# Start-up statistics of the first unit shared between the vector and scalar engines: per-piece batch statistics, their aggregation and the handover into the group sums

A Trainium2 kernel in raw Bass, reviewed for correctness before it was run.

## The reference

~~~python
import numpy as np
import jax
import jax.numpy as jnp
def _softmax(x, axis=-1):
    return jax.nn.softmax(x, axis=axis)
def _gelu(x):
    return jax.nn.gelu(x, approximate=True)
def _silu(x):
    return jax.nn.silu(x)
def _sigmoid(x):
    return jax.nn.sigmoid(x)
def _layernorm(x, axis=-1, eps=1e-5):
    m = jnp.mean(x, axis=axis, keepdims=True)
    v = jnp.var(x, axis=axis, keepdims=True)
    return (x - m) / jnp.sqrt(v + eps)
def _scatter_add(tgt, idx, src, axis=0):
    return tgt.at[idx].add(src)
def _segment_sum(src, seg, n):
    return jax.ops.segment_sum(src, seg, n)
kernel_name = 'mk_conv_preact_d1_conv_nchw384_272142'
def setup_inputs(seed: int = 0):
    np.random.seed(seed)
    _w = jnp.asarray
    def _rec_inputs():
        import jax
        import jax.numpy as jnp
        _gk = jax.random.key(seed)
        x = -4.65e-05 + 0.9999 * jax.random.normal(jax.random.fold_in(_gk, 1), (32, 384, 64, 64), jnp.float32)
        return x
    x = _rec_inputs()
    def _L0_conv_setup():
        import jax, jax.numpy as jnp
        import numpy as np
        H, W = (64, 64)
        STRIDE = 16
        NUM_Y = (H - STRIDE) // STRIDE * 2 + 1
        NUM_X = (W - STRIDE) // STRIDE * 2 + 1
        NUM_POS = NUM_Y * NUM_X - 1
        CHAN_PER_POS = 8
        C = NUM_POS * CHAN_PER_POS
        B = 32
        K = 3
        SIGMA = 0.5
        def _init_offset():
            offs = []
            for ih in range(-(NUM_Y // 2), NUM_Y // 2 + 1):
                for iw in range(-(NUM_X // 2), NUM_X // 2 + 1):
                    if ih == 0 and iw == 0:
                        continue
                    offs.append([iw * STRIDE, ih * STRIDE])
            return np.asarray(offs, dtype=np.float32)
        def _displace(x, off_int):
            xg = x.reshape(B, NUM_POS, CHAN_PER_POS, H, W)
            ox, oy = (off_int[:, 0], off_int[:, 1])
            ys = jnp.arange(H)[None, :] - oy[:, None]
            xs = jnp.arange(W)[None, :] - ox[:, None]
            vy = (ys >= 0) & (ys < H)
            vx = (xs >= 0) & (xs < W)
            ysc = jnp.clip(ys, 0, H - 1)
            xsc = jnp.clip(xs, 0, W - 1)
            g = jnp.take_along_axis(xg, ysc[None, :, None, :, None], axis=3)
            g = jnp.take_along_axis(g, xsc[None, :, None, None, :], axis=4)
            mask = (vy[:, :, None] & vx[:, None, :])[None, :, None, :, :]
            return jnp.where(mask, g, 0.0).reshape(B, C, H, W)
        key = jax.random.key(seed)
        k1, k2 = jax.random.split(key)
        inp = jax.random.normal(k1, (B, C, H, W), dtype=jnp.float32)
        offset = jnp.asarray(_init_offset()) + jax.random.uniform(k2, (NUM_POS, 2), minval=-0.45, maxval=0.45, dtype=jnp.float32)
        return {'inp': inp, 'offset': offset}
    _L0_conv_all = _L0_conv_setup()
    _L0_conv_in = {k: v for k, v in _L0_conv_all.items() if k in ('offset', )}
    del _L0_conv_all
    return {
        "x": x,
        "L0_conv_offset": _L0_conv_in["offset"],
    }
def reference(x, L0_conv_offset):
    import jax
    import jax.numpy as jnp
    def _L0_conv_ref(inp, offset):
        import jax, jax.numpy as jnp
        import numpy as np
        H, W = (64, 64)
        STRIDE = 16
        NUM_Y = (H - STRIDE) // STRIDE * 2 + 1
        NUM_X = (W - STRIDE) // STRIDE * 2 + 1
        NUM_POS = NUM_Y * NUM_X - 1
        CHAN_PER_POS = 8
        C = NUM_POS * CHAN_PER_POS
        B = 32
        K = 3
        SIGMA = 0.5
        def _init_offset():
            offs = []
            for ih in range(-(NUM_Y // 2), NUM_Y // 2 + 1):
                for iw in range(-(NUM_X // 2), NUM_X // 2 + 1):
                    if ih == 0 and iw == 0:
                        continue
                    offs.append([iw * STRIDE, ih * STRIDE])
            return np.asarray(offs, dtype=np.float32)
        def _displace(x, off_int):
            xg = x.reshape(B, NUM_POS, CHAN_PER_POS, H, W)
            ox, oy = (off_int[:, 0], off_int[:, 1])
            ys = jnp.arange(H)[None, :] - oy[:, None]
            xs = jnp.arange(W)[None, :] - ox[:, None]
            vy = (ys >= 0) & (ys < H)
            vx = (xs >= 0) & (xs < W)
            ysc = jnp.clip(ys, 0, H - 1)
            xsc = jnp.clip(xs, 0, W - 1)
            g = jnp.take_along_axis(xg, ysc[None, :, None, :, None], axis=3)
            g = jnp.take_along_axis(g, xsc[None, :, None, None, :], axis=4)
            mask = (vy[:, :, None] & vx[:, None, :])[None, :, None, :, :]
            return jnp.where(mask, g, 0.0).reshape(B, C, H, W)
        off_round = jax.lax.stop_gradient(jnp.round(offset))
        out = _displace(inp, off_round.astype(jnp.int32))
        frac = offset - off_round
        coords = jnp.arange(K, dtype=jnp.float32) - float(K // 2)
        field_x = jnp.broadcast_to(coords[None, :], (K, K))
        field_y = jnp.broadcast_to(coords[:, None], (K, K))
        dx = field_x[None] + frac[:, None, None, 0]
        dy = field_y[None] + frac[:, None, None, 1]
        kern = jnp.exp(-(dx * dx + dy * dy) / (2.0 * SIGMA ** 2))
        kern = kern / jnp.sum(kern, axis=(1, 2), keepdims=True)
        kern = jnp.repeat(kern[:, None, :, :], CHAN_PER_POS, axis=1)
        kern = kern.reshape(C, 1, K, K)
        out = jax.lax.conv_general_dilated(out, kern, window_strides=(1, 1), padding=[(K // 2, K // 2), (K // 2, K // 2)], dimension_numbers=('NCHW', 'OIHW', 'NCHW'), feature_group_count=C)
        return out
    def _gn(v, G=32, eps=1e-5):
        B_, C_, H_, W_ = v.shape
        g = v.reshape(B_, G, C_ // G, H_, W_)
        m = jnp.mean(g, axis=(2, 3, 4), keepdims=True)
        s = jnp.var(g, axis=(2, 3, 4), keepdims=True)
        return ((g - m) / jnp.sqrt(s + eps)).reshape(v.shape)
    def _ln_c(v, eps=1e-6):
        m = jnp.mean(v, axis=1, keepdims=True)
        s = jnp.var(v, axis=1, keepdims=True)
        return (v - m) / jnp.sqrt(s + eps)
    def _ln_t(v, eps=1e-5):
        m = jnp.mean(v, axis=-1, keepdims=True)
        s = jnp.var(v, axis=-1, keepdims=True)
        return (v - m) / jnp.sqrt(s + eps)
    def _to_tokens(v):
        B_, C_, H_, W_ = v.shape
        return v.reshape(B_, C_, H_ * W_).transpose(0, 2, 1)
    def _from_tokens(t, like):
        B_, C_, H_, W_ = like.shape
        return t.transpose(0, 2, 1).reshape(B_, C_, H_, W_)
    x = x + _L0_conv_ref(_gn(x), L0_conv_offset)
    return x
_drawn_inputs = setup_inputs
def setup_inputs(seed=0):
    import zlib
    import numpy as np
    out = dict(_drawn_inputs(seed))
    spreads = {}
    factors = {}
    for name, (base, spread) in spreads.items():
        noise = np.random.default_rng([zlib.crc32(name.encode()), seed]).standard_normal(out[name].shape)
        drawn = base * np.exp(spread * noise) if base else spread * noise
        out[name] = jnp.asarray(drawn.astype(out[name].dtype))
    for name, factor in factors.items():
        out[name] = (out[name] * factor).astype(out[name].dtype)
    return out
~~~

## The kernel before

This version passed the check below.

~~~python
from contextlib import ExitStack
import numpy as np
import concourse.bass as bass
from concourse import mybir
B, C, H, W = 32, 384, 64, 64
HW = H * W
STRIDE = 16
GRID = (H - STRIDE) // STRIDE * 2 + 1
POSITIONS = GRID * GRID - 1
CH = C // POSITIONS
GROUP = C // 32
BT = 128 // CH
CHUNKS = B // BT
UNIT = 3
UNITS = POSITIONS // UNIT
TILES = UNITS * UNIT
SLOTS = 8
ROUNDS = TILES // SLOTS
EPS = 1e-5
COL_TAPS = 3
SMALL = 7
MOVES = 1 + W + 2 + H
ROUND = 1.5 * 2.0 ** 23
FAR = 1000.0
PAIRS = [(j, k) for j in range(UNIT) for k in range(UNIT)
         if {(CH * j + c) // GROUP for c in range(CH)} & {(CH * k + c) // GROUP for c in range(CH)}]
def planned_offsets():
    n = GRID // 2
    return [(ix * STRIDE, iy * STRIDE) for iy in range(-n, n + 1) for ix in range(-n, n + 1) if ix or iy]
def positions_in_order():
    def area(unit):
        return sum((W - abs(x)) * (H - abs(y)) for x, y in planned_offsets()[UNIT * unit:UNIT * (unit + 1)])
    units = sorted(range(UNITS), key=area)
    small, large = units[:UNITS // 2], units[UNITS // 2:]
    large = large[:1] + large[:1:-1] + large[1:2]
    order = [unit for pair in zip(small, large) for unit in pair]
    order[-2:] = order[:-3:-1]
    return [UNIT * unit + j for unit in order for j in range(UNIT)]
def span(shift, size):
    return max(0, shift), size + min(0, shift)
def norm_shift_blur(nc, x, offset, planned, steps, masks, out):
    f32, i32, bf16 = mybir.dt.float32, mybir.dt.int32, mybir.dt.bfloat16
    ALU = mybir.AluOpType
    ACT = mybir.ActivationFunctionType
    AX = mybir.AxisListType
    ORDER = positions_in_order()
    PLAN = planned_offsets()
    NP = POSITIONS
    x_v = x.rearrange("b c y x -> b c (y x)")
    out_v = out.rearrange("b c y x -> b c (y x)")
    ctx = ExitStack()
    with ctx:
        def sb(name, shape, dt=f32):
            return ctx.enter_context(nc.sbuf_tensor(name, shape, dt))
        def sem(name):
            return ctx.enter_context(nc.semaphore(name))
        tiles = sb("tiles", [128, SLOTS, HW])
        normed = sb("normed", [128, 2, H + 2, W + 2])
        rowblur = sb("rowblur", [128, H, W + 2])
        mask = sb("mask", [128, len(PAIRS), 128])
        offs = sb("offs", [128, NP, 2])
        whole = sb("whole", [128, NP, 2])
        frac = sb("frac", [128, NP, 2])
        ratio = sb("ratio", [128, 2, NP, 2])
        tapsum = sb("tapsum", [128, NP, 2])
        middle = sb("middle", [128, NP])
        plan_sb = sb("plan_sb", [1, NP, 2])
        differs = sb("differs", [1, NP * 2])
        flag_f = sb("flag_f", [1, 1])
        flag = sb("flag", [1, 1], i32)
        offs_p = sb("offs_p", [NP, 2])
        steps_sb = sb("steps_sb", [NP, max(H, W)])
        target_f = sb("target_f", [NP, 2, max(H, W)])
        target = sb("target", [NP, 2, max(H, W)], i32)
        minus2 = sb("minus2", [128, 1])
        eps = sb("eps", [128, 1])
        nmean_p = sb("nmean_p", [128, 2, UNIT])
        m2_p = sb("m2_p", [128, 2, UNIT])
        nmean = sb("nmean", [128, UNIT])
        apart = sb("apart", [128, UNIT])
        apart2 = sb("apart2", [128, UNIT])
        var_p = sb("var_p", [128, UNIT])
        std = sb("std", [128, UNIT])
        rstd = sb("rstd", [128, UNIT])
        scale = sb("scale", [128, 2, UNIT])
        shift = sb("shift", [128, 2, UNIT])
        unread = sb("unread", [128, 2, HW], bf16)
        mean_ps = ctx.enter_context(nc.psum_tensor("mean_ps", [128, 512], f32))
        var_ps = ctx.enter_context(nc.psum_tensor("var_ps", [128, 512], f32))
        tables_in = sem("tables_in")
        masks_in = sem("masks_in")
        loaded = [sem(f"loaded{s}") for s in range(SLOTS)]
        stored = [sem(f"stored{s}") for s in range(SLOTS)]
        ready = sem("ready")
        exps = sem("exps")
        nmean_done = sem("nmean_done")
        m2_done = sem("m2_done")
        mean_summed = sem("mean_summed")
        var_summed = sem("var_summed")
        std_done = sem("std_done")
        small_done = sem("small_done")
        normed_done = sem("normed_done")
        edge_done = sem("edge_done")
        first_row_tap = sem("first_row_tap")
        half_free = sem("half_free")
        col_taps = sem("col_taps")
        moved = sem("moved")
        block = ctx.enter_context(nc.Block())
        FRAC_READY, ALL_READY = 6, 19
        @block.sync
        def _(sp):
            def load(chunk, k):
                c = CH * ORDER[k]
                sp.dma_start(tiles[:, k % SLOTS, :],
                             x_v[bass.ds(chunk * BT, BT), c:c + CH, :]).then_inc(loaded[k % SLOTS], 16)
            def store(chunk, k):
                c = CH * ORDER[k]
                sp.dma_start(out_v[bass.ds(chunk * BT, BT), c:c + CH, :],
                             tiles[:, k % SLOTS, :]).then_inc(stored[k % SLOTS], 16)
            def wait_stored(chunk, k):
                sp.wait_ge(stored[k % SLOTS], (chunk * ROUNDS + k // SLOTS + 1) * 16)
            for k in range(SLOTS):
                load(0, k)
                if k == 0:
                    sp.dma_start(offs[:], offset.unsqueeze(0).broadcast_to([128, NP, 2])).then_inc(tables_in, 16)
                    sp.dma_start(plan_sb[:], planned).then_inc(tables_in, 16)
                    sp.dma_start(offs_p[:], offset).then_inc(tables_in, 16)
                    sp.dma_start(steps_sb[:], steps).then_inc(tables_in, 16)
                    sp.dma_start(mask[:], masks).then_inc(masks_in, 16)
            with sp.Fori(0, CHUNKS) as chunk:
                for k in range(TILES):
                    sp.wait_ge(col_taps, 1 + (chunk * TILES + k + 1) * COL_TAPS)
                    store(chunk, k)
                    n = k - 1 + SLOTS
                    if k and n < TILES:
                        wait_stored(chunk, k - 1)
                        load(chunk, n)
                    elif k:
                        with sp.If(chunk < CHUNKS - 1):
                            wait_stored(chunk, k - 1)
                            load((chunk + 1).with_bounds(min_val=1, max_val=CHUNKS - 1), n - TILES)
                with sp.If(chunk < CHUNKS - 1):
                    wait_stored(chunk, TILES - 1)
                    load((chunk + 1).with_bounds(min_val=1, max_val=CHUNKS - 1), SLOTS - 1)
            for s in range(SLOTS):
                sp.wait_ge(stored[s], CHUNKS * ROUNDS * 16)
        @block.tensor
        def _(pe):
            pe.wait_ge(masks_in, 16)
            def sum_groups(ps, src):
                for k in range(UNIT):
                    from_ = [j for j, kk in PAIRS if kk == k]
                    for j in from_:
                        last = nc.tensor.matmul(ps[:, k:k + 1], mask[:, PAIRS.index((j, k)), :], src[:, j:j + 1],
                                                start=(j == from_[0]), stop=(j == from_[-1]))
                return last
            with pe.Fori(0, CHUNKS * UNITS, 2) as pair:
                for a in range(2):
                    pe.wait_ge(nmean_done, (pair + a + 1) * UNIT)
                    sum_groups(mean_ps, nmean_p[:, a, :]).then_inc(mean_summed, 1)
                    pe.wait_ge(small_done, (pair + a) * SMALL + 4)
                    sum_groups(var_ps, var_p).then_inc(var_summed, 1)
        @block.scalar
        def _(act):
            act.wait_ge(ready, FRAC_READY)
            nc.scalar.activation(ratio[:, 0], frac[:], ACT.Exp, bias=minus2[:, 0:1], scale=4.0).then_inc(exps, 1)
            nc.scalar.activation(ratio[:, 1], frac[:], ACT.Exp, bias=minus2[:, 0:1], scale=-4.0).then_inc(exps, 1)
            def mean_pass(chunk, k):
                i, j = divmod(k, UNIT)
                if k or not isinstance(chunk, int):
                    act.wait_ge(nmean_done, chunk * TILES + k)
                act.wait_ge(loaded[k % SLOTS], (chunk * ROUNDS + k // SLOTS + 1) * 16)
                nc.scalar.activation(unread[:, 0], tiles[:, k % SLOTS, :], ACT.Identity, scale=-1.0 / HW,
                                     accum_out=nmean_p[:, i % 2, j:j + 1]).then_inc(nmean_done, 1)
            def square_pass(chunk, k):
                i, j = divmod(k, UNIT)
                if k or not isinstance(chunk, int):
                    act.wait_ge(m2_done, chunk * TILES + k)
                act.wait_ge(nmean_done, chunk * TILES + k + 1)
                nc.scalar.activation(unread[:, 1], tiles[:, k % SLOTS, :], ACT.Square, bias=nmean_p[:, i % 2, j:j + 1],
                                     accum_out=m2_p[:, i % 2, j:j + 1]).then_inc(m2_done, 1)
            def root(chunk, i):
                act.wait_ge(var_summed, chunk * UNITS + i + 1)
                nc.scalar.activation(std[:], var_ps[:, 0:UNIT], ACT.Sqrt, bias=eps[:, 0:1],
                                     scale=1.0 / GROUP).then_inc(std_done, 1)
            def normalise(chunk, k, general):
                i, j = divmod(k, UNIT)
                if j == 0:
                    act.wait_ge(small_done, (chunk * UNITS + i + 1) * SMALL)
                act.wait_ge(half_free, chunk * TILES + k + 1)
                ox, oy = (0, 0) if general else PLAN[ORDER[k]]
                (xa, xb), (ya, yb) = span(ox, W), span(oy, H)
                image = tiles[:, k % SLOTS, :].rearrange("p (y x) -> p y x", x=W)
                nc.scalar.activation(normed[:, k % 2, 1 + ya:1 + yb, 1 + xa:1 + xb],
                                     image[:, ya - oy:yb - oy, xa - ox:xb - ox], ACT.Identity,
                                     bias=shift[:, i % 2, j:j + 1],
                                     scale=scale[:, i % 2, j:j + 1]).then_inc(normed_done, 1)
            def run(general):
                for k in range(UNIT):
                    mean_pass(0, k)
                    square_pass(0, k)
                root(0, 0)
                with act.Fori(0, CHUNKS) as chunk:
                    for k in range(TILES):
                        normalise(chunk, k, general)
                        if k + UNIT < TILES:
                            mean_pass(chunk, k + UNIT)
                            square_pass(chunk, k + UNIT)
                            if k % UNIT == UNIT - 1:
                                root(chunk, k // UNIT + 1)
                        else:
                            with act.If(chunk < CHUNKS - 1):
                                mean_pass(chunk + 1, k + UNIT - TILES)
                                square_pass(chunk + 1, k + UNIT - TILES)
                                if k == TILES - 1:
                                    root(chunk + 1, 0)
            act.wait_ge(ready, ALL_READY)
            off_plan = act.value_load(flag[0:1, 0:1], min_val=0, max_val=1)
            with act.If(off_plan < 1):
                run(False)
            with act.Else():
                run(True)
        @block.vector
        def _(dve):
            steps_done = [0]
            def step(ins):
                steps_done[0] += 1
                ins.then_inc(ready, 1)
                dve.wait_ge(ready, steps_done[0])
            for h in range(2):
                nc.vector.memset(normed[:, h, :, 0:W + 2:W + 1], 0.0).then_inc(half_free, 1)
            nc.vector.memset(rowblur[:, :, 0:W + 2:W + 1], 0.0).then_inc(col_taps, 1)
            step(nc.vector.memset(eps[:], EPS))
            step(nc.vector.memset(minus2[:], -2.0))
            dve.wait_ge(tables_in, 4 * 16)
            step(nc.vector.tensor_scalar(frac[:], offs[:], FAR, -FAR, ALU.min, ALU.max))
            step(nc.vector.tensor_scalar(whole[:], frac[:], ROUND, None, ALU.add))
            step(nc.vector.tensor_scalar(whole[:], whole[:], -ROUND, None, ALU.add))
            step(nc.vector.tensor_tensor(frac[:], frac[:], whole[:], ALU.subtract))
            step(nc.vector.tensor_scalar(offs_p[:], offs_p[:], FAR, -FAR, ALU.min, ALU.max))
            step(nc.vector.tensor_scalar(offs_p[:], offs_p[:], ROUND, None, ALU.add))
            step(nc.vector.tensor_scalar(offs_p[:], offs_p[:], -ROUND, None, ALU.add))
            for a in range(2):
                step(nc.vector.tensor_scalar(target_f[:, a, :], steps_sb[:], offs_p[:, a:a + 1], -1.0,
                                             ALU.add, ALU.max))
            for a in range(2):
                step(nc.vector.tensor_scalar(target[:, a, :], target_f[:, a, :], float((W, H)[a]), 1.0,
                                             ALU.min, ALU.add))
            step(nc.vector.tensor_tensor(differs[:], whole[0:1].rearrange("p n a -> p (n a)"),
                                         plan_sb[:].rearrange("p n a -> p (n a)"), ALU.not_equal))
            step(nc.vector.tensor_reduce(flag_f[:], differs[:], AX.X, ALU.max))
            step(nc.vector.tensor_copy(flag[:], flag_f[:]))
            dve.wait_ge(exps, 2)
            step(nc.vector.scalar_tensor_tensor(tapsum[:], ratio[:, 0], 1.0, ratio[:, 1], ALU.add, ALU.add))
            step(nc.vector.reciprocal(tapsum[:], tapsum[:]))
            step(nc.vector.tensor_tensor(middle[:], tapsum[:, :, 0], tapsum[:, :, 1], ALU.mult))
            assert steps_done[0] == ALL_READY
            def spread_of_unit(chunk, i):
                par, base = i % 2, (chunk * UNITS + i) * SMALL
                dve.wait_ge(mean_summed, chunk * UNITS + i + 1)
                nc.vector.tensor_scalar(nmean[:], mean_ps[:, 0:UNIT], 1.0 / GROUP, None,
                                        ALU.mult).then_inc(small_done, 1)
                dve.wait_ge(small_done, base + 1)
                nc.vector.tensor_tensor(apart[:], nmean[:], nmean_p[:, par, :], ALU.subtract).then_inc(small_done, 1)
                dve.wait_ge(small_done, base + 2)
                nc.vector.tensor_tensor(apart2[:], apart[:], apart[:], ALU.mult).then_inc(small_done, 1)
                dve.wait_ge(small_done, base + 3)
                dve.wait_ge(m2_done, (chunk * UNITS + i + 1) * UNIT)
                nc.vector.scalar_tensor_tensor(var_p[:], m2_p[:, par, :], 1.0 / HW, apart2[:],
                                               ALU.mult, ALU.add).then_inc(small_done, 1)
            def scale_of_unit(chunk, i):
                par, base, p = i % 2, (chunk * UNITS + i) * SMALL, ORDER[UNIT * i]
                dve.wait_ge(std_done, chunk * UNITS + i + 1)
                nc.vector.reciprocal(rstd[:], std[:]).then_inc(small_done, 1)
                dve.wait_ge(small_done, base + 5)
                nc.vector.tensor_tensor(scale[:, par, :], rstd[:], middle[:, p:p + UNIT],
                                        ALU.mult).then_inc(small_done, 1)
                dve.wait_ge(small_done, base + 6)
                nc.vector.tensor_tensor(shift[:, par, :], scale[:, par, :], nmean[:],
                                        ALU.mult).then_inc(small_done, 1)
            def zero_edge(k):
                xa, xb = span(PLAN[ORDER[k]][0], W)
                ya, yb = span(PLAN[ORDER[k]][1], H)
                col = xa if xa > 0 else 1 + xb
                nc.vector.memset(normed[:, k % 2, 1 + ya:1 + yb, col:col + 1], 0.0).then_inc(edge_done, 1)
            def displace(chunk, k):
                g, t = normed[:, k % 2], rowblur
                base = (chunk * TILES + k) * MOVES
                p = ORDER[k]
                dve.wait_ge(col_taps, 1 + (chunk * TILES + k) * COL_TAPS)
                nc.vector.memset(t[:], 0.0).then_inc(moved, 1)
                with dve.Fori(0, W) as c:
                    to = dve.value_load(target[p:p + 1, 0, bass.ds(c, 1)], min_val=0, max_val=W + 1)
                    dve.wait_ge(moved, base + 1 + c)
                    nc.vector.tensor_scalar(t[:, :, bass.ds(to, 1)], g[:, 1:1 + H, bass.ds(c + 1, 1)], 1.0, None,
                                            ALU.mult).then_inc(moved, 1)
                dve.wait_ge(moved, base + 1 + W)
                nc.vector.memset(t[:, :, 0:W + 2:W + 1], 0.0).then_inc(moved, 1)
                nc.vector.memset(g[:], 0.0).then_inc(moved, 1)
                with dve.Fori(0, H) as r:
                    to = dve.value_load(target[p:p + 1, 1, bass.ds(r, 1)], min_val=0, max_val=H + 1)
                    dve.wait_ge(moved, base + 3 + W + r)
                    nc.vector.tensor_scalar(g[:, bass.ds(to, 1), :], t[:, bass.ds(r, 1), :], 1.0, None,
                                            ALU.mult).then_inc(moved, 1)
                dve.wait_ge(moved, base + MOVES)
            def row_taps(chunk, k, general):
                p, n = ORDER[k], chunk * TILES + k
                ox, oy = (0, 0) if general else PLAN[p]
                (xa, xb), (ya, yb) = span(ox, W), span(oy, H)
                dve.wait_ge(normed_done, n + 1)
                if general:
                    displace(chunk, k)
                else:
                    dve.wait_ge(edge_done, n + 1)
                g = normed[:, k % 2, 1 + ya:1 + yb]
                t = rowblur[:, ya:yb]
                dve.wait_ge(col_taps, 1 + n * COL_TAPS)
                near = 1 if xb == W else -1
                ea, eb = max(0, xa - 1), min(W, xb + 1)
                nc.vector.scalar_tensor_tensor(t[:, :, 1 + ea:1 + eb], g[:, :, 1 + ea + near:1 + eb + near],
                                               ratio[:, (near + 1) // 2, p, 0:1], g[:, :, 1 + ea:1 + eb],
                                               ALU.mult, ALU.add).then_inc(first_row_tap, 1)
                fa, fb = max(0, xa + near), min(W, xb + near)
                dve.wait_ge(first_row_tap, n + 1)
                nc.vector.scalar_tensor_tensor(t[:, :, 1 + fa:1 + fb], g[:, :, 1 + fa - near:1 + fb - near],
                                               ratio[:, (1 - near) // 2, p, 0:1], t[:, :, 1 + fa:1 + fb],
                                               ALU.mult, ALU.add).then_inc(half_free, 1)
                dve.wait_ge(half_free, n + 3)
            def column_tap(chunk, k, general, nth):
                p, n = ORDER[k], chunk * TILES + k
                ox, oy = (0, 0) if general else PLAN[p]
                (xa, xb), (ya, yb) = span(ox, W), span(oy, H)
                ea, eb = max(0, xa - 1), min(W, xb + 1)
                image = tiles[:, k % SLOTS, :].rearrange("p (y x) -> p y x", x=W)
                tap = (0, -1, 1)[nth]
                ra, rb = max(0, ya - tap), min(H, yb - tap)
                y = image[:, ra:rb, ea:eb]
                t = rowblur[:, ra + tap:rb + tap, 1 + ea:1 + eb]
                if nth:
                    dve.wait_ge(col_taps, 1 + n * COL_TAPS + nth)
                    ins = nc.vector.scalar_tensor_tensor(y, t, ratio[:, (tap + 1) // 2, p, 1:2], y, ALU.mult, ALU.add)
                else:
                    ins = nc.vector.tensor_tensor(y, t, y, ALU.add)
                ins.then_inc(col_taps, 1)
            def for_next_unit(chunk, k, do):
                i, j = divmod(k, UNIT)
                if j < UNIT - 1:
                    return
                if i + 1 < UNITS:
                    do(chunk, i + 1)
                else:
                    with dve.If(chunk < CHUNKS - 1):
                        do(chunk + 1, 0)
            def run(general):
                spread_of_unit(0, 0)
                scale_of_unit(0, 0)
                if not general:
                    zero_edge(0)
                with dve.Fori(0, CHUNKS) as chunk:
                    for k in range(TILES):
                        row_taps(chunk, k, general)
                        if not general:
                            zero_edge((k + 1) % TILES)
                        column_tap(chunk, k, general, 0)
                        for_next_unit(chunk, k, spread_of_unit)
                        column_tap(chunk, k, general, 1)
                        for_next_unit(chunk, k, scale_of_unit)
                        column_tap(chunk, k, general, 2)
            off_plan = dve.value_load(flag[0:1, 0:1], min_val=0, max_val=1)
            with dve.If(off_plan < 1):
                run(False)
            with dve.Else():
                run(True)
def kernel(x, L0_conv_offset):
    import concourse.bacc as bacc
    from concourse.bass_utils import run_bass_kernel_spmd as launch
    rows = np.arange(128)
    batch, ch = rows // CH, rows % CH
    masks = np.zeros((128, len(PAIRS), 128), np.float32)
    for n, (j, k) in enumerate(PAIRS):
        same = (CH * j + ch)[:, None] // GROUP == (CH * k + ch)[None, :] // GROUP
        masks[:, n, :] = same & (batch[:, None] == batch[None, :])
    arrays = {
        "x": np.ascontiguousarray(x),
        "offset": np.ascontiguousarray(L0_conv_offset),
        "planned": np.array([planned_offsets()], np.float32),
        "steps": np.tile(np.arange(max(H, W), dtype=np.float32), (POSITIONS, 1)),
        "masks": masks,
    }
    nc = bacc.Bacc("TRN2", target_bir_lowering=False, num_devices=1)
    args = [nc.dram_tensor(n, a.shape, mybir.dt.from_np(a.dtype), kind="ExternalInput").ap() for n, a in arrays.items()]
    out = nc.dram_tensor("out", (B, C, H, W), mybir.dt.float32, kind="ExternalOutput").ap()
    norm_shift_blur(nc, *args, out)
    return launch(nc, [arrays], core_ids=[0]).results[0]["out"]
~~~

## The change

Before the first chunk's loop can start, the scalar engine has to make a mean pass and a square pass over each of the first three tiles, while the vector engine waits. This version gives the third tile to the vector engine, which takes batch statistics over eight pieces of 512 elements and aggregates them into a mean and a variance. The scalar engine then writes the negated mean and the variance times `HW` into the columns of `nmean_p` and `m2_p` that its own passes would have filled. The semaphore counts and the rest of the pipeline stay as they were.

~~~diff
--- before.py
+++ after.py
@@ -19,8 +19,9 @@
 EPS = 1e-5
 COL_TAPS = 3
 SMALL = 7
 MOVES = 1 + W + 2 + H
+PIECE = 512
 ROUND = 1.5 * 2.0 ** 23
 FAR = 1000.0
 PAIRS = [(j, k) for j in range(UNIT) for k in range(UNIT)
          if {(CH * j + c) // GROUP for c in range(CH)} & {(CH * k + c) // GROUP for c in range(CH)}]
@@ -84,16 +85,19 @@
         rstd = sb("rstd", [128, UNIT])
         scale = sb("scale", [128, 2, UNIT])
         shift = sb("shift", [128, 2, UNIT])
         unread = sb("unread", [128, 2, HW], bf16)
+        pieces = sb("pieces", [128, HW // PIECE, 6])
+        whole_tile = sb("whole_tile", [128, 2])
         mean_ps = ctx.enter_context(nc.psum_tensor("mean_ps", [128, 512], f32))
         var_ps = ctx.enter_context(nc.psum_tensor("var_ps", [128, 512], f32))
         tables_in = sem("tables_in")
         masks_in = sem("masks_in")
         loaded = [sem(f"loaded{s}") for s in range(SLOTS)]
         stored = [sem(f"stored{s}") for s in range(SLOTS)]
         ready = sem("ready")
         exps = sem("exps")
+        pieces_done = sem("pieces_done")
         nmean_done = sem("nmean_done")
         m2_done = sem("m2_done")
         mean_summed = sem("mean_summed")
         var_summed = sem("var_summed")
@@ -178,8 +182,15 @@
                     act.wait_ge(m2_done, chunk * TILES + k)
                 act.wait_ge(nmean_done, chunk * TILES + k + 1)
                 nc.scalar.activation(unread[:, 1], tiles[:, k % SLOTS, :], ACT.Square, bias=nmean_p[:, i % 2, j:j + 1],
                                      accum_out=m2_p[:, i % 2, j:j + 1]).then_inc(m2_done, 1)
+            def take_over(k):
+                i, j = divmod(k, UNIT)
+                act.wait_ge(pieces_done, HW // PIECE + 1)
+                nc.scalar.activation(nmean_p[:, i % 2, j:j + 1], whole_tile[:, 0:1], ACT.Identity,
+                                     scale=-1.0).then_inc(nmean_done, 1)
+                nc.scalar.activation(m2_p[:, i % 2, j:j + 1], whole_tile[:, 1:2], ACT.Identity,
+                                     scale=float(HW)).then_inc(m2_done, 1)
             def root(chunk, i):
                 act.wait_ge(var_summed, chunk * UNITS + i + 1)
                 nc.scalar.activation(std[:], var_ps[:, 0:UNIT], ACT.Sqrt, bias=eps[:, 0:1],
                                      scale=1.0 / GROUP).then_inc(std_done, 1)
@@ -195,11 +206,12 @@
                                      image[:, ya - oy:yb - oy, xa - ox:xb - ox], ACT.Identity,
                                      bias=shift[:, i % 2, j:j + 1],
                                      scale=scale[:, i % 2, j:j + 1]).then_inc(normed_done, 1)
             def run(general):
-                for k in range(UNIT):
+                for k in range(UNIT - 1):
                     mean_pass(0, k)
                     square_pass(0, k)
+                take_over(UNIT - 1)
                 root(0, 0)
                 with act.Fori(0, CHUNKS) as chunk:
                     for k in range(TILES):
                         normalise(chunk, k, general)
@@ -365,8 +377,14 @@
                         for_next_unit(chunk, k, spread_of_unit)
                         column_tap(chunk, k, general, 1)
                         for_next_unit(chunk, k, scale_of_unit)
                         column_tap(chunk, k, general, 2)
+            tile = tiles[:, UNIT - 1, :].rearrange("p (n e) -> p n e", e=PIECE)
+            dve.wait_ge(loaded[UNIT - 1], 16)
+            for n in range(HW // PIECE):
+                nc.vector.bn_stats(pieces[:, n, :], tile[:, n, :]).then_inc(pieces_done, 1)
+            dve.wait_ge(pieces_done, HW // PIECE)
+            nc.vector.bn_aggr(whole_tile[:], pieces[:].rearrange("p n s -> p (n s)")).then_inc(pieces_done, 1)
             off_plan = dve.value_load(flag[0:1, 0:1], min_val=0, max_val=1)
             with dve.If(off_plan < 1):
                 run(False)
             with dve.Else():
~~~

## The check

The check is the build for the chip, then a run in the instruction-level simulator with its race detector on. The run must end, and the outputs must be finite and agree with the reference within bounds. The ways it can end:

A. it passes
B. a data race: two accesses to the same memory (SBUF, PSUM or DRAM) that nothing orders, a PSUM bank conflict among them
C. a semaphore race: a wait that different increments can meet, or an increment or clear that is not ordered with a wait and can change what the wait sees
D. deadlock or hang: instructions wait on each other for ever, whether the build finds the cycle, the simulator stops, or the run times out
E. NaN or inf turns up in an output or on the way
F. wrong values: finite, but they differ from the reference by more than the check allows
G. a read of memory that was never written or still holds another tile's data, or an access out of bounds
H. the build refuses the kernel: no space, an operand or instruction that the hardware rules do not allow, or a check of the builder such as low-precision accumulation
I. the chip stops the program with an error

## The review, before the run

Constants used below: CHUNKS 2, TILES 48, UNIT 3, UNITS 16, ROUNDS 6, HW 4096. There are therefore eight pieces.

**Tile in slot 2.** The first load is `load(0, 2)`. The vector engine waits with `dve.wait_ge(loaded[UNIT - 1], 16)` before `bn_stats`, and 16 is the full count of the only load issued to that slot so far. The scalar engine no longer waits for this load. Its `normalise(0, 2)` is ordered after it through the load, the vector engine's wait, `pieces_done` and `act.wait_ge(pieces_done, HW // PIECE + 1)`. The vector engine's later writes in `column_tap` follow its own reads, because it waits for `pieces_done` 8. The next load into the slot is tile 10, which waits for tile 2's store. Its consumer waits for `loaded[2]` at 32, which needs both loads.

**`pieces` and `whole_tile`.** The eight `bn_stats` write disjoint columns `pieces[:, n, :]`, so all 48 values are written. The read in `bn_aggr` follows a wait for 8. The Trainium skill's VectorE page warns that the pipeline drain does not make a same-engine read-after-write safe, and this wait covers that case. `bn_aggr` brings the count to 9. No other increment can reach 9, and both tensors are written once in the whole run. Only one of the two `run` branches executes `take_over`, and the same static 9 serves either.

**`nmean_done`.** Two mean passes and one handover give 3. The first wait of the tensor engine is `(pair + a + 1) * UNIT` = 3. Before the handover the scalar engine has already seen 2, through `square_pass(0, 1)`. The loop's first `mean_pass(0, 3)` waits for 3. Later totals are unchanged.

**`m2_done`.** Two square passes and one handover give 3. The handover does not wait for `m2_done` 2, so its increment can be queued behind that of `square_pass(0, 1)`. No wait for the value 2 remains. The next waits are for 3 (`spread_of_unit(0, 0)` and `square_pass(0, 3)`), which need all three increments.

**Shared columns and scratch.** `take_over(2)` writes only column 2 of parity 0. A square pass in flight uses column 1, so the bytes are disjoint. The handover does not touch `unread`. The next writes of `unread` wait for 3 on their semaphores and so follow the passes over tile 1.

**Deadlock.** The vector engine reaches the new block after its 19 `ready` steps, which need only the tables and the two exponentials. It then needs only a preloaded tile. The scalar engine's wait for 9 depends on nothing that it still has to produce. The tensor engine follows.

**Values.** `mean_pass` leaves minus the mean, and the handover writes `-1.0 * mean`. `square_pass` leaves the sum of squared deviations, and the handover writes `4096 * variance`, which is equal if `bn_aggr` gives the population variance. The aggregate's order of mean then variance matches columns 0 and 1. For unit-scale fp32 data the rounding differences are tiny.

**Space.** `tiles` 131072, `normed` 34848, `rowblur` 16896, `unread` 16384, `mask` 3584 and the small tables come to about 207.5 thousand bytes per partition. The new tensors add 192 + 8. The Trainium skill's SBUF page leaves about 208 KiB, or 212992 bytes, after the descriptor scratch, so some 5 KB remain even with padding.

**Operands.** Each `bn_stats` takes `[128, 512]` and writes `[128, 6]`. The one-column activations use `Identity` with an immediate scale, as `mean_pass` does. No PSUM access changes.

**Least trusted place.** It is `nc.vector.bn_aggr(whole_tile[:], pieces[:].rearrange("p n s -> p (n s)"))`. It relies on the builder accepting the flat 48-element form and on the record layout being (count, mean, count times variance) triples. The flattening is contiguous and keeps the piece order, and 48 is a multiple of both 3 and 6, so a refusal or a misreading is unlikely.

Chances: A 89, B 2, C 2, D 1, E 1, F 2, G 0.5, H 2, I 0.5.

Forecast: A

## The result

The version passed the check.

## Which parts matter

Each of these was run through the same check:

- the change without its part at lines 369 to 369 (from `off_plan = dve.value_load(flag[0:1, 0:1], min_val=0, max_val=1)`) of the kernel before: deadlocked ("DeadlockException: Deadlock detected! / simulate(): machine quiescent with 40 timeline(s) still parked — deadlock: /   core 0 I-10061: parked on SemWait { wait: SyncWait { sync_type: semaphore, id: 96, ant_name: Some("barrier_Pool_Activation_PE_DVE_SP_gather"), wait_mode: sem_ge_imm, wait_value: Some(4), wait_reg: None }, receive_overhead_ns: 8 }")

## Why

The change moves one tile's statistics to another engine and must leave three things intact: the ordering, the semaphore totals and the meaning of the numbers. The passing run reported no fault in any of the three. The run with a part left out tests one link.

**The handover.** Eight `bn_stats` each raise `pieces_done` by one, and `bn_aggr` raises it to 9. The scalar engine reads `whole_tile` only after `act.wait_ge(pieces_done, HW // PIECE + 1)`, and 4096 / 512 + 1 is 9. A wait for 8 would have let it read `whole_tile` before `bn_aggr` had written it (not run).

**The left-out run.** It removes the new block ahead of `off_plan = dve.value_load(flag[0:1, 0:1], min_val=0, max_val=1)`.
- In code order the scalar engine makes two mean and square passes, then meets the wait for 9 in `take_over`.
- The vector engine goes straight into `run`, where `spread_of_unit(0, 0)` waits for `mean_summed` 1.
- That count comes from the tensor engine, which waits for `nmean_done` 3.
- The third increment stands after the scalar engine's wait, and nothing raises `pieces_done` any more.

The run deadlocked. The one timeline printed is parked on a barrier semaphore; the chain above comes from the code, not from that message.

**No cycle in the full version.** The vector engine reaches the new block after its 19 `ready` steps and waits there for `loaded[UNIT - 1]` and for the counts of its own `bn_stats`. The sync engine issues that load before its loop. Placed inside `run` after `spread_of_unit(0, 0)`, the block would have closed a circle through `mean_summed`, `nmean_done` and `pieces_done` (not run).

**Same-engine reads.** `dve.wait_ge(pieces_done, HW // PIECE)` stands between the last `bn_stats` and `bn_aggr`. As the review notes, the engine's drain alone does not make such a read safe.

**Totals.** `range(UNIT - 1)` gives two passes and `take_over(UNIT - 1)` gives the third, so `nmean_done` and `m2_done` both stand at 3. The waits for 3 in the tensor engine, in `spread_of_unit(0, 0)` and in the first passes of the loop therefore keep their meaning. With `range(UNIT)` kept, column 2 would have been written twice, and the third ordinary pass alone could have met those waits (not run).

**Numbers.** `mean_pass` leaves minus the mean, and the handover uses `scale=-1.0`. `square_pass` leaves the sum of squared deviations, which `spread_of_unit` multiplies by `1.0 / HW`; the handover uses `scale=float(HW)` on the variance. A lost sign or factor could have changed results in the first unit of chunk 0 only (not run); whether the check's bounds would have caught each is not shown.

**Not settled.** No run isolates the wait for 8, the handover's scales or the flattened `pieces` operand. The pass fits mean in column 0 and variance in column 1, but the size of any rounding difference is not shown. The offsets that `setup_inputs` draws lie within 0.45 of the plan and so select `run(False)`; nothing shows a run of the general branch, or that the start became faster.

## On a chip

The VectorE page of the Trainium skill measured stale same-engine reads on trn2 where no semaphore stands between them; here the code has the wait for 8, so that hazard is covered. Nothing shown tells how closely `bn_stats` and `bn_aggr` on a chip match the simulator's arithmetic, or whether the split saves time.

## The review in hindsight

The forecast was right. The deciding step was the count: `pieces_done` reaches 9 only through `bn_aggr`, `nmean_done` and `m2_done` still reach 3 from the start-up work, and the vector engine, once at the new block, needs nothing more from elsewhere than a preloaded tile. The left-out run bears on the same link, since taking away the producer of the 9 stops the machine.

The place named as least trusted, the flattened operand of `bn_aggr`, was closed by assumption about the record layout and the builder rather than by a line of code. The run then accepted it. The review marked it as the doubtful place and gave it small chances, so this is a limit of the printed text more than a fault in the reasoning.

## What to carry to other kernels

When work moves from one engine to another, recount every semaphore the old work raised, and check that the new producer stands before anything in its own stream that depends on the result. In the left-out run, a wait left without its producers ended in a deadlock. Put a semaphore wait between a vector instruction and a later vector instruction that reads its output, since stale reads have been measured on trn2 without one. Compare the sign and scale of the value handed over with what the replaced instruction left there.
